# Three-stage network with quantised weights, masked multi-head attention and dense layers

A Trainium2 kernel in raw Bass, and a series of changes to it. Each change is traced through the code, then its result is given.

The kernel runs three blocks: `weights_block` quantises and transposes feed-forward weights, `head_attention_block` does 16-head masked attention over eight sequences, and `dense_block` runs the remaining layers. In the attention block GpSimd splits queries and keys into three bf16 parts, the sync engine stores them to DRAM and reloads them as the stacks `Qs` and `Ks`, whose 108 rows are 96 part rows, 9 mask rows and 3 rows for the score maximum. TensorE computes `row_scores` for the maxima and `column_scores` for the probabilities, ScalarE takes the exponentials, and VectorE does layer norm (except its power of -0.5, which GpSimd takes), maxima, normalisation and the residual. In that block each engine has its own program with a first body, a `Fori` loop and two closing bodies. Counting semaphores such as `b_pe`, `filled`, `maxrow`, `out_done` and `out_store` order the engines and the DMAs.

## The inputs

The reference program's inputs, by name, type and shape:

~~~text
x: float32 [8, 256, 512]
ctx_2048: float32 [8, 256, 512]
mask_Bx1x2048_fk1: float32 [8, 1, 512]
mask_BxSx4224_bf0: bool [8, 256, 1056]
L0_xattn_Wq: float32 [256, 256]
L0_xattn_bq: float32 [256]
L0_xattn_Wk: float32 [256, 256]
L0_xattn_bk: float32 [256]
L0_xattn_Wv: float32 [256, 256]
L0_xattn_bv: float32 [256]
L0_ffn_weight1: bfloat16 [1408, 512]
L0_ffn_weight2: bfloat16 [1408, 512]
L0_ffn_weight3: bfloat16 [512, 1408]
L1_xattn_wq: float32 [512, 512]
L1_xattn_wk: float32 [512, 512]
L1_xattn_wv: float32 [512, 512]
L1_xattn_wo: float32 [512, 512]
L1_ffn_w1: float32 [1408, 512]
L1_ffn_w2: float32 [1408, 512]
L1_ffn_w3: float32 [512, 1408]
~~~

## The kernel

This version passes the check below. Parts that the changes do not touch are left out, as marked.

~~~python
from contextlib import ExitStack
import concourse.bass as bass
from concourse import mybir
F32 = mybir.dt.float32
BF16 = mybir.dt.bfloat16
FP16 = mybir.dt.float16
ALU = mybir.AluOpType
ACT = mybir.ActivationFunctionType
AX = mybir.AxisListType
P = 128
B = 8
S = 256
D = 512
F = 1408
DK = D // P
SK = S // P
FK = F // P
HEADS = 16
HD = S // HEADS
G = 4
NG = HEADS // G
LN_EPS = 1e-5
NEG = 1.0e6
Q_PART = [0, 0, 0, 1, 1, 2]
K_PART = [0, 1, 2, 0, 1, 0]
MASK_ROW = len(Q_PART) * HD
MASK_ROWS = 9
MAX_ROW = MASK_ROW + MASK_ROWS
STACK = MAX_ROW + 3
LEVEL = [-1.0, -0.6953125, -0.5234375, -0.39453125, -0.28515625, -0.1845703125, -0.09130859375, 0.0,
         0.07958984375, 0.1611328125, 0.24609375, 0.337890625, 0.44140625, 0.5625, 0.72265625, 1.0]
FROM = [None, -0.84375, -0.60546875, -0.45703125, -0.337890625, -0.234375, -0.1376953125, -0.04541015625,
        0.0400390625, 0.12060546875, 0.2041015625, 0.29296875, 0.390625, 0.50390625, 0.64453125, 0.86328125]
QB = 64
BLOCKS = F * D // QB
BPP = BLOCKS // P
SP_P = 88
ROUND = 1.5 * 2.0 ** 23
XS = 1024.0
HS = 64.0
def wait(eng, sem, value):
    if isinstance(value, int) and value <= 0:
        return
    eng.wait_ge(sem, value)
class Carrier:
    def __init__(self, engine, junk):
        self.engine, self.junk, self.n = engine, junk, 0
    def __call__(self):
        self.n = self.n % (self.junk.shape[1] - 1) + 1
        self.engine.tensor_tensor(self.junk[:, self.n:self.n + 1], self.junk[:, 0:1], self.junk[:, 0:1], ALU.add)
class Chain:
    def __init__(self, eng, sem, base=0):
        self.eng, self.sem, self.base, self.n = eng, sem, base, 0
    def __call__(self, instruction):
        instruction.then_inc(self.sem, 1)
        self.n += 1
        self.eng.wait_ge(self.sem, self.base + self.n)
def make_tools(nc, ctx):
    def sb(name, shape, dt):
        return ctx.enter_context(nc.sbuf_tensor(name, shape, dt))
    def ps(name, shape, dt=F32):
        return ctx.enter_context(nc.psum_tensor(name, shape, dt))
    def sem(name):
        return ctx.enter_context(nc.semaphore(name))
    return sb, ps, sem
def weights_block(nc, keep, dram, A):
    with ExitStack() as ctx:
        sb, ps, sem = make_tools(nc, ctx)
# ... lines 69 to 127 left out
        def blocks_of(flat, w):
            return flat[w].rearrange("(i p j) -> p i j", p=P, j=width[w] // QB)
# ... lines 130 to 134 left out
        with nc.Block() as block:
            @block.sync
            def _(sp):
                sp.dma_start(mk[:], A["mask"].rearrange("b o t -> (b o) t")).then_inc(mask_in, 16)
                for w in range(3):
                    if w:
                        sp.wait_ge(peak_done, w)
                    sp.dma_start(wn[:].rearrange("p (i d) -> p i d", d=width[w]), nat[w]).then_inc(w_in, 16)
                    sp.wait_ge(peak_done, w + 1)
                    sp.dma_start(blocks_of(dram["peak"], w),
                                 peak[:, w, :].rearrange("p (i j) -> p i j", j=width[w] // QB)).then_inc(peak_out, 16)
                sp.wait_ge(peak_out, 48)
                sp.dma_start(pk[:], dram["peak"].rearrange("w (p j) -> p w j", p=SP_P)).then_inc(peak_in, 16)
                for w in range(3):
                    sp.wait_ge(scaled, w) if w else None
                    sp.dma_start(wn[:].rearrange("p (i d) -> p i d", d=width[w]), nat[w]).then_inc(w_in, 16)
                    if w == 0:
                        sp.wait_ge(rep_done, 1)
                        sp.dma_start(dram["rep"].rearrange("w (p j) -> p w j", p=SP_P), rp[:]).then_inc(rep_out, 16)
                        sp.wait_ge(rep_out, 16)
                        for v in range(3):
                            sp.dma_start(rep[:, v, :].rearrange("p (i j) -> p i j", j=width[v] // QB),
                                         blocks_of(dram["rep"], v)).then_inc(rep_in, 16)
                sp.wait_ge(mask_done, 1)
                sp.dma_start(dram["rowq"], rowq[:]).then_inc(mask_out, 16)
                sp.dma_start(dram["rowk"], rowk[:]).then_inc(mask_out, 16)
                sp.wait_ge(mask_out, 32)
            @block.gpsimd
            def _(pool):
                nc.gpsimd.memset(keep["identf"][:], 0.0).then_inc(const_a, 1)
                nc.gpsimd.memset(keep["identb"][:], 0.0).then_inc(const_a, 1)
                nc.gpsimd.memset(ones[:], 1.0).then_inc(const_b, 1)
                pool.wait_ge(const_a, 2)
                for t in (keep["identf"], keep["identb"]):
                    nc.gpsimd.affine_select(out=t[:], in_=t[:], compare_op=ALU.not_equal, fill=1.0, base=0,
                                            pattern=[[-1, P]], channel_multiplier=1).then_inc(const_b, 1)
            @block.scalar
            def _(act):
                for w in range(3):
                    act.wait_ge(tern, w) if w else None
                    act.dma_start(wf[:].rearrange("p (k f) -> p k f", k=flt[w].shape[1]), flt[w]).then_inc(wf_in, 16)
                    act.wait_ge(wf_in, 16 * (w + 1))
                    nc.scalar.activation(lo[:], wf[:], ACT.Abs,
                                         accum_out=asum[:, w:w + 1]).then_inc(abs_done, 1)
                for n, (w, k, i, m) in enumerate(jobs):
                    if n % 2 == 0:
                        act.wait_ge(turned, n + 1)
                        nc.scalar.activation(keep["f0"][w][:, k, P * i:P * (i + m)], pt[n % 2][:, 0:P * m],
                                             ACT.Copy).then_inc(turned_act, 1)
            @block.tensor
            def _(pe):
                pe.wait_ge(const_b, 3)
                for w in range(3):
                    pe.wait_ge(abs_done, w + 1)
                    nc.tensor.matmul(pm[:, w:w + 1], ones[:], asum[:, w:w + 1],
                                     start=True, stop=True).then_inc(gamma_pe, 1)
                pe.wait_ge(sum_done, 1)
                nc.tensor.matmul(pm[0:SP_P, 8:11], ones[0:SP_P, 0:SP_P], psum_[:],
                                 start=True, stop=True).then_inc(mean_pe, 1)
                for n, (w, k, i, m) in enumerate(jobs):
                    pe.wait_ge(wq_done, w + 1)
                    if n >= 2:
                        pe.wait_ge(turned_act if n % 2 == 0 else turned_dve, n // 2)
                    src = lo[:].rearrange("p (i d) -> p i d", d=width[w])
                    for e in range(m):
                        last = nc.tensor.transpose(pt[n % 2][:, P * e:P * (e + 1)],
                                                   src[:, i + e, P * k:P * (k + 1)], keep["identb"][:])
                    last.then_inc(turned, 1)
            @block.vector
            def _(dve):
# ... lines 205 to 207 left out
                step(nc.vector.memset(rowk[:, MASK_ROWS:MASK_ROWS + 3, :], 1.0))
                def parts(src, a, b, c):
                    step(nc.vector.tensor_copy(a, src))
                    step(nc.vector.tensor_tensor(mr[:], src, a, ALU.subtract))
# ... lines 212 to 236 left out
                step(nc.vector.reciprocal(rpeak[:], peak[:]))
                nc.vector.tensor_reduce(psum_[:], pk[:], AX.X, ALU.add).then_inc(sum_done, 1)
                dve.wait_ge(mean_pe, 1)
                step(nc.vector.tensor_scalar(mean[:], pm[0:SP_P, 8:11], 1.0 / BLOCKS, None, ALU.mult))
# ... lines 241 to 253 left out
                step(nc.vector.tensor_tensor(dq6, qs6, rq[:].unsqueeze(2).broadcast_to([SP_P, 6, QB]), ALU.mult))
                nc.vector.tensor_tensor(rp[:], dq[:], mean_b, ALU.add).then_inc(rep_done, 1)
                for w in range(3):
                    dve.wait_ge(w_in, 16 * (w + 4))
# ... lines 258 to 277 left out
                    for n, (v, k, i, m) in enumerate(jobs):
                        if v == w and n % 2 == 1:
                            dve.wait_ge(turned, n + 1)
                            nc.vector.tensor_copy(keep["f0"][w][:, k, P * i:P * (i + m)],
                                                  pt[n % 2][:, 0:P * m]).then_inc(turned_dve, 1)
                dve.wait_ge(turned_dve, len(jobs) // 2)
def head_attention_block(nc, keep, dram, A):
    with ExitStack() as ctx:
# ... lines 286 to 288 left out
        wv = sb("wv", [P, SK, S], F32)
        bq = sb("bq", [P, SK], F32)
        bq4 = sb("bq4", [P, SK], F32)
        bk = sb("bk", [P, SK], F32)
        bv = sb("bv", [P, S], F32)
        halfpow = sb("halfpow", [P, SK], F32)
        pjunk = sb("pjunk", [P, 64], F32)
        vjunk = sb("vjunk", [P, 64], F32)
        xin = sb("xin", [P, SK, D], F32)
        cx = sb("cx", [P, SK, D], F32)
        xres = sb("xres", [P, SK, D], F32)
        xout = sb("xout", [P, SK, D], F32)
        tgt = sb("tgt", [P, SK, D], F32)
        st = sb("st", [P, SK, 6], F32)
        mv = sb("mv", [P, SK, 2], F32)
# ... lines 304 to 319 left out
        U = sb("U", [P, D], F32)
        rs = sb("rs", [P, DK, G], F32)
        O = sb("O", [P, DK, S], F32)
# ... lines 323 to 332 left out
        maxrow = [sem(f"maxrow{i}") for i in range(NG)]
        x_t = A["x"].rearrange("b (k p) d -> b p k d", p=P)
        c_t = A["ctx"].rearrange("b (k p) d -> b p k d", p=P)
        x1_t = dram["x1"].rearrange("b (k p) d -> b p k d", p=P)
        m_row = A["mask"]
        m_col = A["mask"].rearrange("b o (k p) -> b p (o k)", p=P)
        FILL = 16 * (2 * len(Q_PART) + 2)
        LNCH = 3
        MISC = {
            (0, 0): [("q", 0, 1), ("k", 0, 1)], (0, 1): [("t", 3, -1)], (0, 2): [("nm", 1, 0)],
            (0, 3): [("o", 0, -1), ("o", 1, -1)],
            (1, 0): [("q", 1, 1), ("k", 1, 1)], (1, 1): [("t", 0, 0)], (1, 2): [("nm", 2, 0)],
            (2, 1): [("t", 1, 0)], (2, 2): [("nm", 3, 0)], (2, 3): [("v", 0, 1), ("v", 1, 1)],
            (3, 1): [("t", 2, 0)], (3, 2): [("nm", 0, 1)],
        }
        PROLOGUE = [("q", 0, 0), ("k", 0, 0), ("q", 1, 0), ("k", 1, 0), ("v", 0, 0), ("v", 1, 0), ("nm", 0, 0)]
        def emptied(job, b):
# ... lines 350 to 353 left out
            if kind == "v":
                return s["v_dve"], 2 * n + i + 1
            if kind == "t":
                return s["t_done"], 4 * n + i + 1
            if kind == "nm":
                return s["nm_act"], 4 * n + i + 1
            return s["out_done"], 2 * n + i + 1
        def present(job, first, last):
            return not (job[2] < 0 and first) and not (job[2] > 0 and last)
        steady = [j for k in sorted(MISC) for j in MISC[k]]
        def before(job, b, first, last):
            here = [j for j in steady if present(j, first, last)]
            at = here.index(job)
# ... lines 367 to 372 left out
        def over_sequences(eng, body):
            body(0, True, False, False)
            with eng.Fori(1, B - 2) as b:
                body(b, False, False, False)
            body(B - 2, False, False, True)
            body(B - 1, False, True, True)
        @block.sync
        def _(sp):
            for t, src in ((wq, "a0wqt"), (wk, "a0wkt"), (wv, "a0wvt")):
                sp.dma_start(t[:], A[src].rearrange("(k p) o -> p k o", p=P)).then_inc(s["w_in"], 16)
            for t, src in ((bq, "a0bq"), (bk, "a0bk")):
                sp.dma_start(t[:], A[src].rearrange("(k p) -> p k", p=P),
                             allow_slow_non_contiguous=True).then_inc(s["w_in"], 16)
            sp.dma_start(bv[:], A["a0bv"].partition_broadcast(P)).then_inc(s["w_in"], 16)
            def load_x(b):
                wait(sp, s["ln_done"], 2 * b)
                sp.dma_start(xin[:], x_t[b]).then_inc(s["x_in"], 16)
            def load_ctx(b):
                wait(sp, s["v_pe"], 2 * b)
                sp.dma_start(cx[:], c_t[b]).then_inc(s["cx_in"], 16)
            def load_msrc(b):
                wait(sp, s["vt_ready"], 4 * b)
                sp.dma_start(msrc[:], m_col[b], allow_slow_non_contiguous=True).then_inc(s["msrc_in"], 16)
            def load_mrow(b):
                wait(sp, s["mrow_read"], 4 * b)
                sp.dma_start(mrow[:], m_row[b, 0].partition_broadcast(P)).then_inc(s["mrow_in"], 16)
            def store_parts(b, ot):
                for n, to in enumerate((dram["q"], dram["k"])):
                    sp.wait_ge(s["q_pool"], 4 * b + 2 * ot + n + 1)
                    sp.dma_start(to[b, :, P * ot:P * (ot + 1), :].rearrange("r p t -> p r t"),
                                 qp[n][:]).then_inc(q_out[n], 16)
            def fill(b, g):
                wait(sp, s["b_pe"], 64 * b + 16 * (g + 1) - 64)
                stored = 16 * (2 * b + g // 2 + 1)
                sp.wait_ge(q_out[0], stored)
                sp.wait_ge(q_out[1], stored)
                for stack, part, src in ((Qs, Q_PART, "q"), (Ks, K_PART, "k")):
                    for r, m in enumerate(part):
                        sp.dma_start(stack[HD * r:HD * (r + 1), g, :, :],
                                     dram[src][b, m, 4 * HD * g:4 * HD * (g + 1), :].rearrange(
                                         "(h d) t -> d h t", d=HD)).then_inc(filled[g], 16)
                rq, rk = dram["rowq"][b], dram["rowk"][b]
                sp.dma_start(Qs[MASK_ROW:MAX_ROW, g, :, :],
                             rq.unsqueeze(1).broadcast_to([MASK_ROWS, G, D])).then_inc(filled[g], 16)
                sp.dma_start(Ks[MASK_ROW:STACK, g, :, :],
                             rk.unsqueeze(1).broadcast_to([MASK_ROWS + 3, G, D])).then_inc(filled[g], 16)
            def max_rows(b, g):
                sp.wait_ge(s["nm_act"], 4 * b + g + 1)
                for r in range(3):
                    sp.dma_start(Qs[MAX_ROW + r:MAX_ROW + r + 1, g, :, :],
                                 nrow[g % 2][G * r:G * (r + 1), :]).then_inc(maxrow[g], 16)
            load_x(0)
            load_mrow(0)
            load_ctx(0)
            load_msrc(0)
            load_x(1)
            for ot in range(2):
                store_parts(0, ot)
                fill(0, 2 * ot)
                fill(0, 2 * ot + 1)
            load_ctx(1)
            load_mrow(1)
            max_rows(0, 0)
            def body(b, first, last, ending):
                if not ending:
                    load_x(b + 2)
                if not last:
                    store_parts(b + 1, 0)
                    fill(b + 1, 0)
                if not first:
                    wait(sp, s["out_done"], 2 * b - 2)
                    sp.dma_start(xres[:], x_t[b - 1]).then_inc(s["xr_in"], 16)
                    sp.wait_ge(s["t_done"], 4 * b)
                sp.dma_start(mtgt[:], m_col[b], allow_slow_non_contiguous=True).then_inc(s["mtgt_in"], 16)
                max_rows(b, 1)
                if not first:
                    sp.wait_ge(s["out_done"], 2 * b)
                    sp.dma_start(x1_t[b - 1], xout[:]).then_inc(s["out_store"], 16)
                if not last:
                    store_parts(b + 1, 1)
                    fill(b + 1, 1)
                max_rows(b, 2)
                if not last:
                    fill(b + 1, 2)
                max_rows(b, 3)
                if not last:
                    load_msrc(b + 1)
                if not ending:
                    load_mrow(b + 2)
                    load_ctx(b + 2)
                if not last:
                    fill(b + 1, 3)
                    max_rows(b + 1, 0)
            over_sequences(sp, body)
            sp.dma_start(xres[:], x_t[B - 1]).then_inc(s["xr_in"], 16)
            sp.wait_ge(s["out_done"], 2 * B)
            sp.dma_start(x1_t[B - 1], xout[:]).then_inc(s["out_store"], 16)
            sp.wait_ge(s["out_store"], 16 * B)
        @block.tensor
        def _(pe):
            def misc(job, b, first, last):
                kind, i, ahead = job
                n = b + ahead
                prev, at = before(job, b, first, last)
                wait(pe, *emptied(prev, at))
                run(kind, i, n)
# ... lines 479 to 514 left out
            def row_scores(b, g, u):
                if u == 0:
                    pe.wait_ge(filled[g], FILL * (b + 1))
                wait(pe, s["max_done"], 64 * b + 16 * g + u - 3)
                j, tt = u // 4, u % 4
                nc.tensor.matmul(pA[tt][:], Qs[0:MAX_ROW, g, j, P * tt:P * (tt + 1)], Ks[0:MAX_ROW, g, j, :],
                                 start=True, stop=True).then_inc(s["a_pe"], 1)
            def column_scores(b, g, c, j):
                if c == 0 and j == 0:
                    pe.wait_ge(maxrow[g], 48 * (b + 1))
                wait(pe, s["exp_done"], 64 * b + 16 * g + 4 * c + j - 1)
                nc.tensor.matmul(pB[j % 2][:], Ks[:, g, j, P * c:P * (c + 1)], Qs[:, g, j, :],
                                 start=True, stop=True).then_inc(s["b_pe"], 1)
            def values(b, g, c):
                pe.wait_ge(s["exp_done"], 64 * b + 16 * g + 4 * c + 4)
                if c == 0:
# ... lines 531 to 547 left out
            for u in range(8):
                row_scores(0, 1, u)
            def body(b, first, last, ending):
                for g in range(NG):
                    for c in range(DK):
                        ahead = g + 1 if c < 2 else g + 2
                        nb, ng = (b, ahead) if ahead < NG else (b + 1, ahead - NG)
                        u0 = 8 + 4 * c if c < 2 else 4 * (c - 2)
                        for j in range(G):
                            column_scores(b, g, c, j)
                            if not (last and ahead >= NG):
                                row_scores(nb, ng, u0 + j)
                        jobs = [x for x in MISC.get((g, c), []) if present(x, first, last)]
                        if jobs:
                            misc(jobs[0], b, first, last)
                        if c:
                            values(b, g, c - 1)
                        elif g:
                            values(b, g - 1, DK - 1)
                        elif not first:
                            values(b - 1, NG - 1, DK - 1)
                        for x in jobs[1:]:
                            misc(x, b, first, last)
# ... lines 571 to 579 left out
        def _(act):
            def q_evac(b, i):
                for n, name in enumerate("qk"):
                    act.wait_ge(s["q_pe"], 4 * b + 2 * i + n + 1)
                    if n == 0:
                        act.wait_ge(s["bias"], 1)
                    wait(act, s["q_pool"], 4 * b + 2 * i + n - 1)
                    nc.scalar.activation(qf[n][:], pM[:], ACT.Identity, bias=(bq4 if n == 0 else bk)[:, i:i + 1],
                                         scale=0.25 if n == 0 else 1.0).then_inc(s["q_act"], 1)
            def nm_evac(b, g):
                act.wait_ge(s["nm_pe"], 4 * b + g + 1)
                if g >= 2:
                    act.wait_ge(maxrow[g - 2], 48 * (b + 1))
                else:
                    wait(act, maxrow[g + 2], 48 * b)
                nc.scalar.activation(nrow[g % 2][:], pM[0:3 * G, :], ACT.Copy).then_inc(s["nm_act"], 1)
            def exps(b, g, c):
                for j in range(G):
                    act.wait_ge(s["b_pe"], 64 * b + 16 * g + 4 * c + j + 1)
                    if j == 0:
                        wait(act, s["av_pe"], 16 * b + 4 * (g - 1) + c + 1)
                    nc.scalar.activation(prob[:, c, j, :], pB[j % 2][:], ACT.Exp).then_inc(s["exp_done"], 1)
            def av_evac(b, g):
                act.wait_ge(s["av_pe"], 16 * b + 4 * g + 4)
                wait(act, s["t_pe"], 4 * b + g)
                nc.scalar.activation(U[:], pV[:], ACT.Copy).then_inc(s["av_act"], 1)
            q_evac(0, 0)
            q_evac(0, 1)
            nm_evac(0, 0)
            def body(b, first, last, ending):
                for g in range(NG):
                    for c in range(DK):
                        exps(b, g, c)
                        if c == 0:
                            if g < 2 and not last:
                                q_evac(b + 1, g)
                            if g:
                                av_evac(b, g - 1)
                            elif not first:
                                av_evac(b - 1, NG - 1)
                        if c == 2:
                            if g < NG - 1:
                                nm_evac(b, g + 1)
                            elif not last:
                                nm_evac(b + 1, 0)
            over_sequences(act, body)
            av_evac(B - 1, NG - 1)
        @block.gpsimd
        def _(pool):
            carry = Carrier(nc.gpsimd, pjunk)
            nc.gpsimd.memset(halfpow[:], -0.5)
            nc.gpsimd.memset(pjunk[:], 0.0).then_inc(s["const_ln"], 1)
            nc.gpsimd.memset(vt[:], 0.0).then_inc(s["vt_zero"], 1)
            pool.wait_ge(s["vt_zero"], 1)
            nc.gpsimd.memset(vt[:, :, :, :, HD:HD + 1], 1.0).then_inc(s["vt_zero"], 1)
            pool.wait_ge(s["vt_zero"], 2)
            pool.wait_ge(s["const_ln"], 1)
            def ln_pow(b):
                pool.wait_ge(s["ln_var"], b + 1)
                wait(pool, s["ln_done"], 2 * b)
                nc.gpsimd.tensor_tensor(rstd[:], mv[:, :, 1], halfpow[:], ALU.pow).then_inc(s["ln_rstd"], 1)
            def split(b, i):
                for n in range(2):
# ... lines 643 to 645 left out
                    if i == 0 and n == 0:
                        pool.wait_ge(s["mrow_in"], 16 * (b + 1))
                    wait(pool, q_out[n], 16 * (2 * b + i))
                    wait(pool, s["q_pool"], e)
                    nc.gpsimd.tensor_tensor(qf[n][:], qf[n][:], mrow[:], ALU.mult).then_inc(s["mrow_read"], 1)
                    pool.wait_ge(s["mrow_read"], e + 1)
                    carry()
                    nc.gpsimd.tensor_scalar(qp[n][:, 0, :], qf[n][:], 1.0, 0.0, ALU.mult, ALU.add).then_inc(s["plch"], 1)
                    pool.wait_ge(s["plch"], 3 * e + 1)
                    nc.gpsimd.tensor_tensor(qr[:], qf[n][:], qp[n][:, 0, :], ALU.subtract).then_inc(s["plch"], 1)
                    pool.wait_ge(s["plch"], 3 * e + 2)
                    carry()
                    nc.gpsimd.tensor_scalar(qp[n][:, 1, :], qr[:], 1.0, 0.0, ALU.mult, ALU.add).then_inc(s["plch"], 1)
                    pool.wait_ge(s["plch"], 3 * e + 3)
                    nc.gpsimd.tensor_tensor(qp[n][:, 2, :], qr[:], qp[n][:, 1, :], ALU.subtract).then_inc(s["q_pool"], 1)
            def max_parts(b, g):
                e = 4 * b + g
                src = nmx[:, g % 2, :, :]
                pool.wait_ge(s["max_done"], 16 * (e + 1))
                wait(pool, s["nm_pe"], e)
                wait(pool, s["nmp_done"], e)
                carry()
                nc.gpsimd.tensor_scalar(nmp[:, 0], src, 1.0, 0.0, ALU.mult, ALU.add).then_inc(s["nm_a"], 1)
                pool.wait_ge(s["nm_a"], 3 * e + 1)
                nc.gpsimd.tensor_tensor(nmr[:], src, nmp[:, 0], ALU.subtract).then_inc(s["nm_a"], 1)
                pool.wait_ge(s["nm_a"], 3 * e + 2)
                carry()
                nc.gpsimd.tensor_scalar(nmp[:, 1], nmr[:], 1.0, 0.0, ALU.mult, ALU.add).then_inc(s["nm_a"], 1)
                pool.wait_ge(s["nm_a"], 3 * e + 3)
                nc.gpsimd.tensor_tensor(nmp[:, 2], nmr[:], nmp[:, 1], ALU.subtract).then_inc(s["nmp_done"], 1)
            def value_group(b, g):
                if g == 0:
                    pool.wait_ge(s["v_dve"], 2 * b + 2)
                    pool.wait_ge(s["msrc_in"], 16 * (b + 1))
                wait(pool, s["av_pe"], 16 * b + 4 * (g - 1))
                carry()
                for c in range(DK):
                    x = nc.gpsimd.tensor_scalar(vt[:, g % 2, c, :, 0:HD],
                                                vst[:, c, 4 * HD * g:4 * HD * (g + 1)].rearrange("p (j d) -> p j d", d=HD),
                                                msrc[:, c:c + 1], 1.0, ALU.mult, ALU.mult)
                    x.then_inc(s["vt_ready"] if c == DK - 1 else s["vcopy"], 1)
            ln_pow(0)
# ... lines 688 to 691 left out
            max_parts(0, 0)
            def body(b, first, last, ending):
                for g in range(NG):
                    if g < NG - 1:
                        value_group(b, g + 1)
                        max_parts(b, g + 1)
                    elif not last:
                        value_group(b + 1, 0)
                        max_parts(b + 1, 0)
                    if not last and g < 2:
                        split(b + 1, g)
                    if g == 2 and not ending:
                        ln_pow(b + 2)
            over_sequences(pool, body)
        @block.vector
        def _(dve):
            def ln_stats(b):
                dve.wait_ge(s["x_in"], 16 * (b + 1))
                for k in range(SK):
                    nc.vector.bn_stats(st[:, k, :], xin[:, k, :]).then_inc(s["ln_stat"], 1)
                for k in range(SK):
                    dve.wait_ge(s["ln_stat"], 4 * b + k + 1)
                    carry()
                    nc.vector.bn_aggr(mv[:, k, :], st[:, k, :]).then_inc(s["ln_stat"], 1)
                dve.wait_ge(s["ln_stat"], 4 * b + 4)
                nc.vector.tensor_scalar(mv[:, :, 1], mv[:, :, 1], LN_EPS, None, ALU.add).then_inc(s["ln_var"], 1)
            def ln_apply(b):
                dve.wait_ge(s["ln_rstd"], b + 1)
                wait(dve, s["q_pe"], 4 * b - 1)
                for k in range(SK):
                    nc.vector.tensor_scalar(tgt[:, k, :], xin[:, k, :], mv[:, k, 0:1], rstd[:, k:k + 1],
                                            ALU.subtract, ALU.mult).then_inc(s["ln_done"], 1)
# ... lines 724 to 737 left out
            def normalise(b, g):
# ... lines 739 to 742 left out
                t4 = pM[:].rearrange("p (t j c) -> p t j c", t=DK, c=32)
                nc.vector.reciprocal(rs[:], t4[:, :, :, HD]).then_inc(s["t_a"], 1)
                dve.wait_ge(s["t_a"], 2 * e + 1)
                nc.vector.tensor_tensor(rs[:], rs[:], mtgt[:].unsqueeze(2).broadcast_to([P, DK, G]),
# ... lines 747 to 749 left out
                    wait(dve, s["o_pe"], 2 * b)
                nc.vector.tensor_tensor(O[:, :, 4 * HD * g:4 * HD * (g + 1)].rearrange("p t (j d) -> p t j d", d=HD),
                                        t4[:, :, :, 0:HD], rs[:].unsqueeze(3).broadcast_to([P, DK, G, HD]),
                                        ALU.mult).then_inc(s["t_done"], 1)
            def residual(b):
                dve.wait_ge(s["xr_in"], 16 * (b + 1))
                wait(dve, s["out_store"], 16 * b)
                for i in range(SK):
                    dve.wait_ge(s["o_pe"], 2 * b + i + 1)
                    nc.vector.tensor_tensor(xout[:, i, :], pM[:], xres[:, i, :], ALU.add).then_inc(s["out_done"], 1)
            dve.wait_ge(s["w_in"], 96)
            carry = Carrier(nc.vector, vjunk)
            step0 = Chain(dve, s["dch"])
            step0(nc.vector.memset(vjunk[:], 0.0))
            nc.vector.tensor_scalar(bq4[:], bq[:], 0.25, None, ALU.mult).then_inc(s["bias"], 1)
            ln_stats(0)
            ln_apply(0)
            v_evac(0, 0)
            v_evac(0, 1)
            ln_stats(1)
            ln_apply(1)
            maxima(0, 0, 0, 16)
            maxima(0, 1, 0, 8)
            def body(b, first, last, ending):
                for g in range(NG):
                    for c in range(DK):
# ... lines 776 to 795 left out
            residual(B - 1)
def dense_block(nc, keep, dram, A, out):
    with ExitStack() as ctx:
        sb, ps, sem = make_tools(nc, ctx)
        wat = {n: sb("w1" + n, [P, DK, D], F32) for n in ("q", "k", "v", "o")}
        halfpow = sb("halfpow2", [P, 2], F32)
        vjunk = sb("vjunk2", [P, 64], F32)
        x = sb("x_res", [P, 2, SK, D], F32)
        xn = sb("x_norm", [P, SK, D], F32)
        st = sb("stats", [P, SK, 6], F32)
        mv = sb("meanvar", [P, SK, 2], F32)
        rstd = sb("rstd2", [P, SK], F32)
        xh = sb("xh", [P, DK, S], FP16)
# ... lines 809 to 841 left out
        UPS = [(f, min(2, FK - f)) for f in range(0, FK, 2)]
        def ups(l, h):
            return [("up", l, h, n) for n in range(len(UPS))]
        JOBS = (ups(0, 0) + [("turn", 0, 1, 0), ("down", 0, 0, 0)] + ups(0, 1)
# ... lines 846 to 851 left out
        N = len(JOBS)
        assert N % 4 == 0
        ACTS = {"up", "q", "k", "v", "s", "pt", "av", "turn"}
        DVES = {"up", "s", "down", "wo"}
# ... lines 856 to 859 left out
        A_PER = sum(acts(j) for j in JOBS)
        D_PER = sum(dves(j) for j in JOBS)
# ... lines 862 to 867 left out
        def dve_at(it, n):
            return D_PER * it + sum(dves(j) for j in JOBS[:n + 1]) + 1
# ... lines 870 to 890 left out
        def _(sp):
            for h in range(2):
                sp.dma_start(x[:, h], x_src[h]).then_inc(x_in[h], 16)
            for n in ("q", "k", "v", "o"):
                sp.dma_start(wat[n][:], A[f"a1w{n}t"].rearrange("(k p) e -> p k e", p=P)).then_inc(w_in, 16)
            def contexts(it, h):
                sp.dma_start(cn[h][:], c_src[2 * it + h]).then_inc(c_in[h], 16)
                sp.dma_start(ct[h][:], ct_src[2 * it + h]).then_inc(c_in[h], 16)
            def body(it, last=False):
                for h in range(2):
                    wait(sp, made, made_at(it, find("av", 1, h)) - N)
                    contexts(it, h)
                for h in range(2):
                    sp.wait_ge(dve_did, dve_at(it, find("down", 2, h)) - (last and h == 1))
                    sp.dma_start(o_dst[2 * it + h], x[:, h]).then_inc(x_out[h], 16)
                    sp.wait_ge(x_out[h], 16 * (it + 1))
                    if not last:
                        sp.dma_start(x[:, h], x_src[2 * it + 2 + h]).then_inc(x_in[h], 16)
            body(0)
            with sp.Fori(1, B // 2 - 1) as it:
                body(it)
            body(B // 2 - 1, True)
        @block.tensor
        def _(pe):
# ... lines 915 to 936 left out
            def product(it, job, ps_):
# ... lines 938 to 962 left out
                if kind in "qk":
                    if kind == "q":
                        pe.wait_ge(act_did, turn_count("act", it, 1, h))
                    for e in range(DK):
                        for k in range(DK):
# ... lines 968 to 1011 left out
            def body(it, last=False):
                for n, job in enumerate(JOBS):
                    if last and job == ("turn", 0, 0, 0):
                        continue
                    free(it, n)
                    if job[0] == "turn":
                        idx = ln_index(it, job[1], job[2]) + (6 if job[1:3] == (0, 0) else 0)
                        y = turn(it, job[1], job[2], bank[n % 4], 2 * idx + 2)
                    else:
                        y = product(it, job, bank[n % 4])
                    y.then_inc(made, 1)
# ... lines 1023 to 1026 left out
        @block.scalar
        def _(act):
            def part(it, n, job, count):
                kind, l, h, i = job
                src = bank[n % 4]
                act.wait_ge(made, count)
                flat = src[:].rearrange("p a b -> p (a b)")
                if kind == "turn":
                    if l == 1:
                        wait(act, made, made_at(it, find("v", 1, 1)) - N if h == 0 else made_at(it, find("v", 1, 0)))
                        y = nc.scalar.activation(xt[:].rearrange("p k t -> p (k t)"), flat, ACT.Copy)
                    else:
                        y = nc.scalar.activation(xh[:].rearrange("p k t -> p (k t)"), flat, ACT.Copy, scale=XS)
                elif kind == "up":
                    m = UPS[i][1]
                    wait(act, dve_did, dve_at(it, n) - 1)
                    y = nc.scalar.activation(th[:, 0:m, :], src[:, 0:m, 0:S], ACT.Tanh, scale=0.5 / XS)
                elif kind in ("q", "k", "v", "pt", "av"):
                    dst = {"q": qt, "k": kt, "v": v[h], "pt": pT, "av": oT}[kind]
                    y = nc.scalar.activation(dst[:].rearrange("p a b -> p (a b)"), flat, ACT.Copy)
                else:
                    act.wait_ge(dve_did, dve_at(it, n))
                    for t in range(SK):
                        y = nc.scalar.activation(pr[h][:, t, :], src[:, t, :], ACT.Exp, bias=bias[:, t:t + 1],
                                                 scale=float(D) ** -0.5, accum_out=rsum[h][:, t:t + 1])
                        if t < SK - 1:
                            y.then_inc(chain_a, 1)
                y.then_inc(act_did, 1)
            part(0, N - 2, JOBS[N - 2], 1)
            def body(it, last=False):
                for n, job in enumerate(JOBS):
                    if acts(job) and not (last and job == ("turn", 0, 0, 0)):
                        part(it, n, job, made_at(it, n))
            body(0)
            with act.Fori(1, B // 2 - 1) as it:
                body(it)
            body(B // 2 - 1, True)
        @block.gpsimd
        def _(pool):
            nc.gpsimd.memset(halfpow[:], -0.5).then_inc(const, 1)
            pool.wait_ge(const, 1)
            def power(n):
                pool.wait_ge(ln_var, n + 1)
                wait(pool, ln_done, 2 * n)
                nc.gpsimd.tensor_tensor(rstd[:], mv[:, :, 1], halfpow[:], ALU.pow).then_inc(ln_rstd, 1)
            power(0)
            with pool.Fori(1, 3 * B) as n:
                power(n)
        @block.vector
        def _(dve):
            def norm(it, l, h, step):
                idx = ln_index(it, l, h)
                if l == 0:
                    dve.wait_ge(x_in[h], 16 * (it + 1))
                for k in range(SK):
                    x_ = nc.vector.bn_stats(st[:, k, :], x[:, h, k, :])
                step(x_)
                carry()
                for k in range(SK):
                    x_ = nc.vector.bn_aggr(mv[:, k, :], st[:, k, :])
                step(x_)
                nc.vector.tensor_scalar(mv[:, :, 1], mv[:, :, 1], LN_EPS, None, ALU.add).then_inc(ln_var, 1)
                dve.wait_ge(ln_rstd, idx + 1)
                order = [(0, 0), (0, 1), (1, 0), (1, 1), (2, 0), (2, 1)]
# ... lines 1091 to 1095 left out
                for k in range(SK):
                    nc.vector.tensor_scalar(xn[:, k, :], x[:, h, k, :], mv[:, k, 0:1], rstd[:, k:k + 1],
                                            ALU.subtract, ALU.mult).then_inc(ln_done, 1)
            def part(it, n, job, count, acount, step):
                kind, l, h, i = job
                src = bank[n % 4]
# ... lines 1102 to 1128 left out
                elif kind == "down":
                    dve.wait_ge(made, count)
                    s_ = 0.5 / (XS * XS) if l == 0 else 1.0 / HS
                    nc.vector.scalar_tensor_tensor(x[:, h].rearrange("p a b -> p (a b)"), flat, s_,
                                                   x[:, h].rearrange("p a b -> p (a b)"), ALU.mult,
                                                   ALU.add).then_inc(dve_did, 1)
                elif kind == "s":
                    dve.wait_ge(made, count)
# ... lines 1137 to 1140 left out
                    step(nc.vector.reciprocal(rinv[:], rsum[h][:]))
                    for t in range(SK):
                        y = nc.vector.scalar_tensor_tensor(x[:, h, t, :], src[:, t, :], rinv[:, t:t + 1], x[:, h, t, :],
                                                           ALU.mult, ALU.add)
                    y.then_inc(dve_did, 1)
                    dve.wait_ge(dve_did, dve_at(it, n))
            carry = Carrier(nc.vector, vjunk)
            start = Chain(dve, chain)
            start(nc.vector.memset(vjunk[:], 0.0))
            norm(0, 0, 0, start)
            part(0, N - 2, JOBS[N - 2], 1, 1, start)
            norm(0, 0, 1, start)
            lead = start.n
            def body(it, last=False, base=None):
                step = Chain(dve, chain, base)
                for n, job in enumerate(JOBS):
                    if not dves(job) or (last and job == ("turn", 0, 0, 0)):
                        continue
                    skipped = last and n == N - 1
                    part(it, n, job, made_at(it, n) - skipped, act_at(it, n), step)
                    kind, l, h, _ = job
                    if kind in ("down", "wo") and l < 2:
                        dve.wait_ge(dve_did, dve_at(it, n))
                        norm(it, l + 1, h, step)
                    elif kind == "down" and not last:
                        norm(it + 1, 0, h, step)
                return step.n
# ... lines 1168 to 1171 left out
def build(nc, A, out, stop_after=3):
    dram = {
        "peak": nc.dram_tensor("scr_peak", (3, BLOCKS), F32, kind="Internal").ap(),
        "rep": nc.dram_tensor("scr_rep", (3, BLOCKS), BF16, kind="Internal").ap(),
        "rowq": nc.dram_tensor("scr_rowq", (B, MASK_ROWS, D), BF16, kind="Internal").ap(),
        "rowk": nc.dram_tensor("scr_rowk", (B, MASK_ROWS + 3, D), BF16, kind="Internal").ap(),
        "q": nc.dram_tensor("scr_q", (B, 3, S, D), BF16, kind="Internal").ap(),
        "k": nc.dram_tensor("scr_k", (B, 3, S, D), BF16, kind="Internal").ap(),
        "x1": nc.dram_tensor("scr_x1", (B, S, D), F32, kind="Internal").ap(),
# ... lines 1181 to 1193 left out
_INS = {
# ... lines 1195 to 1197 left out
}
_TURNED = {
    "ctxt": "ctx_2048", "a0wqt": "L0_xattn_Wq", "a0wkt": "L0_xattn_Wk", "a0wvt": "L0_xattn_Wv",
    "a1wqt": "L1_xattn_wq", "a1wkt": "L1_xattn_wk", "a1wvt": "L1_xattn_wv", "a1wot": "L1_xattn_wo",
    "f1w1t": "L1_ffn_w1", "f1w2t": "L1_ffn_w2", "f1w3t": "L1_ffn_w3",
}
def kernel(**inputs):
    import numpy as np
    import concourse.bacc as bacc
    from concourse.bass_utils import run_bass_kernel_spmd
    nc = bacc.Bacc("TRN2", target_bir_lowering=False, num_devices=1)
    arrays, A = {}, {}
    for name, of in list(_INS.items()) + list(_TURNED.items()):
        a = np.asarray(inputs[of])
        if name in _TURNED:
            a = np.swapaxes(a, -1, -2)
        a = np.ascontiguousarray(a)
        arrays[f"in_{name}"] = a
        A[name] = nc.dram_tensor(f"in_{name}", a.shape, mybir.dt.from_np(a.dtype), kind="ExternalInput").ap()
    out = nc.dram_tensor("out_x", (B, S, D), F32, kind="ExternalOutput").ap()
    build(nc, A, out)
    r = run_bass_kernel_spmd(nc, [arrays], core_ids=[0])
    return r.results[0]["out_x"]
~~~

## The check

Each version is built for the chip and then run in the instruction-level simulator with its race detector on. The run must end, and the outputs must be finite and agree with the reference within bounds. A version can fail by a data race (a PSUM bank conflict among them), a semaphore race, a deadlock, NaN or inf, wrong values, a read of memory that it has not written, or a refusal by the build. The simulator fills memory that was never written with NaN and refuses most reads of bytes that still belong to an earlier tile.

## Change 1, to the kernel above

~~~diff
--- before.py
+++ after.py
@@ -336,7 +336,7 @@
         x1_t = dram["x1"].rearrange("b (k p) d -> b p k d", p=P)
         m_row = A["mask"]
         m_col = A["mask"].rearrange("b o (k p) -> b p (o k)", p=P)
-        FILL = 16 * (2 * len(Q_PART) + 2)
+        FILL = 16 * 8
         LNCH = 3
         MISC = {
             (0, 0): [("q", 0, 1), ("k", 0, 1)], (0, 1): [("t", 3, -1)], (0, 2): [("nm", 1, 0)],
@@ -406,11 +406,16 @@
                 stored = 16 * (2 * b + g // 2 + 1)
                 sp.wait_ge(q_out[0], stored)
                 sp.wait_ge(q_out[1], stored)
-                for stack, part, src in ((Qs, Q_PART, "q"), (Ks, K_PART, "k")):
-                    for r, m in enumerate(part):
-                        sp.dma_start(stack[HD * r:HD * (r + 1), g, :, :],
-                                     dram[src][b, m, 4 * HD * g:4 * HD * (g + 1), :].rearrange(
-                                         "(h d) t -> d h t", d=HD)).then_inc(filled[g], 16)
+                r = 0
+                for m in (3, 2, 1):
+                    rows = slice(HD * r, HD * (r + m))
+                    of = slice(4 * HD * g, 4 * HD * (g + 1))
+                    part = dram["q"][b, Q_PART[r], of, :].rearrange("(d h) t -> d (h t)", d=HD)
+                    parts = dram["k"][b, 0:m, of, :].rearrange("r (d h) t -> r d (h t)", d=HD)
+                    sp.dma_start(Qs[rows, g, :, :].rearrange("p h t -> p (h t)"),
+                                 part.unsqueeze(0).broadcast_to([m, HD, G * D])).then_inc(filled[g], 16)
+                    sp.dma_start(Ks[rows, g, :, :].rearrange("p h t -> p (h t)"), parts).then_inc(filled[g], 16)
+                    r += m
                 rq, rk = dram["rowq"][b], dram["rowk"][b]
                 sp.dma_start(Qs[MASK_ROW:MAX_ROW, g, :, :],
                              rq.unsqueeze(1).broadcast_to([MASK_ROWS, G, D])).then_inc(filled[g], 16)
@@ -432,29 +437,26 @@
                 fill(0, 2 * ot + 1)
             load_ctx(1)
             load_mrow(1)
-            max_rows(0, 0)
             def body(b, first, last, ending):
+                if not first:
+                    wait(sp, s["out_done"], 2 * b - 2)
+                    sp.dma_start(xres[:], x_t[b - 1]).then_inc(s["xr_in"], 16)
                 if not ending:
                     load_x(b + 2)
                 if not last:
                     store_parts(b + 1, 0)
                     fill(b + 1, 0)
                 if not first:
-                    wait(sp, s["out_done"], 2 * b - 2)
-                    sp.dma_start(xres[:], x_t[b - 1]).then_inc(s["xr_in"], 16)
                     sp.wait_ge(s["t_done"], 4 * b)
                 sp.dma_start(mtgt[:], m_col[b], allow_slow_non_contiguous=True).then_inc(s["mtgt_in"], 16)
-                max_rows(b, 1)
                 if not first:
                     sp.wait_ge(s["out_done"], 2 * b)
                     sp.dma_start(x1_t[b - 1], xout[:]).then_inc(s["out_store"], 16)
                 if not last:
                     store_parts(b + 1, 1)
                     fill(b + 1, 1)
-                max_rows(b, 2)
                 if not last:
                     fill(b + 1, 2)
-                max_rows(b, 3)
                 if not last:
                     load_msrc(b + 1)
                 if not ending:
@@ -462,7 +464,6 @@
                     load_ctx(b + 2)
                 if not last:
                     fill(b + 1, 3)
-                    max_rows(b + 1, 0)
             over_sequences(sp, body)
             sp.dma_start(xres[:], x_t[B - 1]).then_inc(s["xr_in"], 16)
             sp.wait_ge(s["out_done"], 2 * B)
@@ -521,7 +522,7 @@
                                  start=True, stop=True).then_inc(s["a_pe"], 1)
             def column_scores(b, g, c, j):
                 if c == 0 and j == 0:
-                    pe.wait_ge(maxrow[g], 48 * (b + 1))
+                    pe.wait_ge(maxrow[g], 16 * (b + 1))
                 wait(pe, s["exp_done"], 64 * b + 16 * g + 4 * c + j - 1)
                 nc.tensor.matmul(pB[j % 2][:], Ks[:, g, j, P * c:P * (c + 1)], Qs[:, g, j, :],
                                  start=True, stop=True).then_inc(s["b_pe"], 1)
@@ -589,10 +590,12 @@
             def nm_evac(b, g):
                 act.wait_ge(s["nm_pe"], 4 * b + g + 1)
                 if g >= 2:
-                    act.wait_ge(maxrow[g - 2], 48 * (b + 1))
+                    act.wait_ge(maxrow[g - 2], 16 * (b + 1))
                 else:
-                    wait(act, maxrow[g + 2], 48 * b)
+                    wait(act, maxrow[g + 2], 16 * b)
                 nc.scalar.activation(nrow[g % 2][:], pM[0:3 * G, :], ACT.Copy).then_inc(s["nm_act"], 1)
+                act.wait_ge(s["nm_act"], 4 * b + g + 1)
+                act.dma_start(Qs[MAX_ROW:MAX_ROW + 3, g, :, :], nrow[g % 2][:]).then_inc(maxrow[g], 16)
             def exps(b, g, c):
                 for j in range(G):
                     act.wait_ge(s["b_pe"], 64 * b + 16 * g + 4 * c + j + 1)
@@ -1201,6 +1204,14 @@
     "a1wqt": "L1_xattn_wq", "a1wkt": "L1_xattn_wk", "a1wvt": "L1_xattn_wv", "a1wot": "L1_xattn_wo",
     "f1w1t": "L1_ffn_w1", "f1w2t": "L1_ffn_w2", "f1w3t": "L1_ffn_w3",
 }
+_HEAD_INNER = ("a0bq", "a0bk", "a0wqt", "a0wkt")
+def laid_out(name, a):
+    import numpy as np
+    if name in _TURNED:
+        a = np.swapaxes(a, -1, -2)
+    if name in _HEAD_INNER:
+        a = a.reshape(a.shape[:-1] + (NG, G, HD)).swapaxes(-1, -2).reshape(a.shape)
+    return np.ascontiguousarray(a)
 def kernel(**inputs):
     import numpy as np
     import concourse.bacc as bacc
@@ -1208,10 +1219,7 @@
     nc = bacc.Bacc("TRN2", target_bir_lowering=False, num_devices=1)
     arrays, A = {}, {}
     for name, of in list(_INS.items()) + list(_TURNED.items()):
-        a = np.asarray(inputs[of])
-        if name in _TURNED:
-            a = np.swapaxes(a, -1, -2)
-        a = np.ascontiguousarray(a)
+        a = laid_out(name, np.asarray(inputs[of]))
         arrays[f"in_{name}"] = a
         A[name] = nc.dram_tensor(f"in_{name}", a.shape, mybir.dt.from_np(a.dtype), kind="ExternalInput").ap()
     out = nc.dram_tensor("out_x", (B, S, D), F32, kind="ExternalOutput").ap()
~~~

The change permutes the query and key weights so fill loads the Qs and Ks parts in six wider DMAs, issues the maximum rows as one DMA from nm_evac, and moves the xres load earlier. Two things are to be checked: whether the merged loads keep every Qs row paired with its Ks row, and whether nm_evac's DMA into Qs follows all earlier column_scores reads of that group.

`HD` is 16, so the loop over `m` in `(3, 2, 1)` starts at `r` = 0, 3 and 5 and covers stack rows 0–47, 48–79 and 80–95. `Q_PART[r]` gives parts 0, 1 and 2, repeated 3, 2 and 1 times; `0:m` gives key parts 0, 1, 2, then 0, 1, then 0. That is `Q_PART` against `K_PART`, entry by entry. `laid_out` moves feature (h, d) of each group to `d * G + h` on both sides, and `"(d h) t -> d (h t)"` reads it back. Six loads plus two mask loads add 128, which is `FILL`.

`column_scores` raises `b_pe` 16 times per group. ACT reaches `nm_evac(b, g + 1)` after `exps(b, g, 2)`, which waits for 64b + 16g + 12; the previous sequence's reads of that group end at 64b + 16g - 32. `nm_evac(b + 1, 0)` follows a wait for 64b + 60, and its reads end at 64b + 16. Matmuls complete in program order (the Trainium skill, "TensorE: Matmul & The Clock Gate"), so those reads precede the DMA.

Verdict: it passes the check.

Result: the version passed the check.

## Change 2, on top of change 1

This one passes the check and is taken as given; a later change starts from it.

~~~diff
--- before.py
+++ after.py
@@ -421,11 +421,6 @@
                              rq.unsqueeze(1).broadcast_to([MASK_ROWS, G, D])).then_inc(filled[g], 16)
                 sp.dma_start(Ks[MASK_ROW:STACK, g, :, :],
                              rk.unsqueeze(1).broadcast_to([MASK_ROWS + 3, G, D])).then_inc(filled[g], 16)
-            def max_rows(b, g):
-                sp.wait_ge(s["nm_act"], 4 * b + g + 1)
-                for r in range(3):
-                    sp.dma_start(Qs[MAX_ROW + r:MAX_ROW + r + 1, g, :, :],
-                                 nrow[g % 2][G * r:G * (r + 1), :]).then_inc(maxrow[g], 16)
             load_x(0)
             load_mrow(0)
             load_ctx(0)
~~~

## Change 3, to the kernel above

~~~diff
--- before.py
+++ after.py
@@ -42,12 +42,8 @@
     if isinstance(value, int) and value <= 0:
         return
     eng.wait_ge(sem, value)
-class Carrier:
-    def __init__(self, engine, junk):
-        self.engine, self.junk, self.n = engine, junk, 0
-    def __call__(self):
-        self.n = self.n % (self.junk.shape[1] - 1) + 1
-        self.engine.tensor_tensor(self.junk[:, self.n:self.n + 1], self.junk[:, 0:1], self.junk[:, 0:1], ALU.add)
+def carry(engine, junk):
+    engine.tensor_tensor(junk[:], junk[:], junk[:], ALU.add)
 class Chain:
     def __init__(self, eng, sem, base=0):
         self.eng, self.sem, self.base, self.n = eng, sem, base, 0
@@ -292,8 +288,8 @@
         bk = sb("bk", [P, SK], F32)
         bv = sb("bv", [P, S], F32)
         halfpow = sb("halfpow", [P, SK], F32)
-        pjunk = sb("pjunk", [P, 64], F32)
-        vjunk = sb("vjunk", [P, 64], F32)
+        pjunk = sb("pjunk", [P, 1], F32)
+        vjunk = sb("vjunk", [P, 1], F32)
         xin = sb("xin", [P, SK, D], F32)
         cx = sb("cx", [P, SK, D], F32)
         xres = sb("xres", [P, SK, D], F32)
@@ -626,7 +622,6 @@
             av_evac(B - 1, NG - 1)
         @block.gpsimd
         def _(pool):
-            carry = Carrier(nc.gpsimd, pjunk)
             nc.gpsimd.memset(halfpow[:], -0.5)
             nc.gpsimd.memset(pjunk[:], 0.0).then_inc(s["const_ln"], 1)
             nc.gpsimd.memset(vt[:], 0.0).then_inc(s["vt_zero"], 1)
@@ -649,12 +644,12 @@
                     wait(pool, s["q_pool"], e)
                     nc.gpsimd.tensor_tensor(qf[n][:], qf[n][:], mrow[:], ALU.mult).then_inc(s["mrow_read"], 1)
                     pool.wait_ge(s["mrow_read"], e + 1)
-                    carry()
+                    carry(nc.gpsimd, pjunk)
                     nc.gpsimd.tensor_scalar(qp[n][:, 0, :], qf[n][:], 1.0, 0.0, ALU.mult, ALU.add).then_inc(s["plch"], 1)
                     pool.wait_ge(s["plch"], 3 * e + 1)
                     nc.gpsimd.tensor_tensor(qr[:], qf[n][:], qp[n][:, 0, :], ALU.subtract).then_inc(s["plch"], 1)
                     pool.wait_ge(s["plch"], 3 * e + 2)
-                    carry()
+                    carry(nc.gpsimd, pjunk)
                     nc.gpsimd.tensor_scalar(qp[n][:, 1, :], qr[:], 1.0, 0.0, ALU.mult, ALU.add).then_inc(s["plch"], 1)
                     pool.wait_ge(s["plch"], 3 * e + 3)
                     nc.gpsimd.tensor_tensor(qp[n][:, 2, :], qr[:], qp[n][:, 1, :], ALU.subtract).then_inc(s["q_pool"], 1)
@@ -664,12 +659,12 @@
                 pool.wait_ge(s["max_done"], 16 * (e + 1))
                 wait(pool, s["nm_pe"], e)
                 wait(pool, s["nmp_done"], e)
-                carry()
+                carry(nc.gpsimd, pjunk)
                 nc.gpsimd.tensor_scalar(nmp[:, 0], src, 1.0, 0.0, ALU.mult, ALU.add).then_inc(s["nm_a"], 1)
                 pool.wait_ge(s["nm_a"], 3 * e + 1)
                 nc.gpsimd.tensor_tensor(nmr[:], src, nmp[:, 0], ALU.subtract).then_inc(s["nm_a"], 1)
                 pool.wait_ge(s["nm_a"], 3 * e + 2)
-                carry()
+                carry(nc.gpsimd, pjunk)
                 nc.gpsimd.tensor_scalar(nmp[:, 1], nmr[:], 1.0, 0.0, ALU.mult, ALU.add).then_inc(s["nm_a"], 1)
                 pool.wait_ge(s["nm_a"], 3 * e + 3)
                 nc.gpsimd.tensor_tensor(nmp[:, 2], nmr[:], nmp[:, 1], ALU.subtract).then_inc(s["nmp_done"], 1)
@@ -678,7 +673,7 @@
                     pool.wait_ge(s["v_dve"], 2 * b + 2)
                     pool.wait_ge(s["msrc_in"], 16 * (b + 1))
                 wait(pool, s["av_pe"], 16 * b + 4 * (g - 1))
-                carry()
+                carry(nc.gpsimd, pjunk)
                 for c in range(DK):
                     x = nc.gpsimd.tensor_scalar(vt[:, g % 2, c, :, 0:HD],
                                                 vst[:, c, 4 * HD * g:4 * HD * (g + 1)].rearrange("p (j d) -> p j d", d=HD),
@@ -711,7 +706,7 @@
                     nc.vector.bn_stats(st[:, k, :], xin[:, k, :]).then_inc(s["ln_stat"], 1)
                 for k in range(SK):
                     dve.wait_ge(s["ln_stat"], 4 * b + k + 1)
-                    carry()
+                    carry(nc.vector, vjunk)
                     nc.vector.bn_aggr(mv[:, k, :], st[:, k, :]).then_inc(s["ln_stat"], 1)
                 dve.wait_ge(s["ln_stat"], 4 * b + 4)
                 nc.vector.tensor_scalar(mv[:, :, 1], mv[:, :, 1], LN_EPS, None, ALU.add).then_inc(s["ln_var"], 1)
@@ -758,7 +753,6 @@
                     dve.wait_ge(s["o_pe"], 2 * b + i + 1)
                     nc.vector.tensor_tensor(xout[:, i, :], pM[:], xres[:, i, :], ALU.add).then_inc(s["out_done"], 1)
             dve.wait_ge(s["w_in"], 96)
-            carry = Carrier(nc.vector, vjunk)
             step0 = Chain(dve, s["dch"])
             step0(nc.vector.memset(vjunk[:], 0.0))
             nc.vector.tensor_scalar(bq4[:], bq[:], 0.25, None, ALU.mult).then_inc(s["bias"], 1)
@@ -799,7 +793,7 @@
         sb, ps, sem = make_tools(nc, ctx)
         wat = {n: sb("w1" + n, [P, DK, D], F32) for n in ("q", "k", "v", "o")}
         halfpow = sb("halfpow2", [P, 2], F32)
-        vjunk = sb("vjunk2", [P, 64], F32)
+        vjunk = sb("vjunk2", [P, 1], F32)
         x = sb("x_res", [P, 2, SK, D], F32)
         xn = sb("x_norm", [P, SK, D], F32)
         st = sb("stats", [P, SK, 6], F32)
@@ -1081,7 +1075,7 @@
                 for k in range(SK):
                     x_ = nc.vector.bn_stats(st[:, k, :], x[:, h, k, :])
                 step(x_)
-                carry()
+                carry(nc.vector, vjunk)
                 for k in range(SK):
                     x_ = nc.vector.bn_aggr(mv[:, k, :], st[:, k, :])
                 step(x_)
@@ -1144,7 +1138,6 @@
                                                            ALU.mult, ALU.add)
                     y.then_inc(dve_did, 1)
                     dve.wait_ge(dve_did, dve_at(it, n))
-            carry = Carrier(nc.vector, vjunk)
             start = Chain(dve, chain)
             start(nc.vector.memset(vjunk[:], 0.0))
             norm(0, 0, 0, start)
~~~

The change replaces the Carrier class, which wrote rotating columns of a junk buffer, with a function carry that adds a one-column buffer to itself in place. Two things are to be checked: whether successive carries on vjunk in ln_stats and norm are separated by waits that cover the earlier one, and whether the same holds for pjunk across value_group, max_parts and split.

`SK` is 2, and in `ln_stats(0)` the two `bn_stats` raise `ln_stat` to 1 and 2. The next loop issues a wait for 1, a carry and `bn_aggr`, then a wait for 2, a carry and `bn_aggr`. The new `carry` reads and writes the only column of `vjunk` and raises no semaphore. The wait for 2 is met by the second `bn_stats`, which stands ahead of the first carry. The second carry therefore reads `vjunk` with nothing ordering it after the first carry's write. Both add 0.0 to 0.0, so on a chip a stale read gives the same zero. In `norm`, the `step(x_)` after `bn_aggr` covers its carry.

`pjunk` holds a second fault: after `value_group`'s carry, `max_parts` waits on `max_done`, `nm_pe` and the previous `nmp_done`, not on `vt_ready`, before its own carry. The `vjunk` conflict is met first, because Pool's `ln_pow(0)` waits for `ln_var`, raised behind both carries of `ln_stats(0)`.

Verdict: it fails with a data race.

Result: the version failed with a data race.

~~~text
RaceCondition: Single-core race (core 0)
READ(vjunk) without proper synchronization with prior op WRITE(vjunk) which is DVE instruction #163, but this READ is only synchronized with DVE instructions through #162.
Prior Instruction I-4800 : DVE TensorTensor wait:S[ln_stat]>=1 out=[dt.float32@vjunk_set:[[1, 128], [1, 1]]] in=[dt.float32@vjunk_set:[[1, 128], [1, 1]], dt.float32@vjunk_set:[[1, 128], [1, 1]]] op=AluOpType.add 
Current Instruction I-4803 : DVE TensorTensor wait:S[ln_stat]>=2 out=[dt.float32@vjunk_set:[[1, 128], [1, 1]]] in=[dt.float32@vjunk_set:[[1, 128], [1, 1]], dt.float32@vjunk_set:[[1, 128], [1, 1]]] op=AluOpType.add 
~~~

## Change 4, on top of change 2

~~~diff
--- before.py
+++ after.py
@@ -294,6 +294,7 @@
         halfpow = sb("halfpow", [P, SK], F32)
         pjunk = sb("pjunk", [P, 64], F32)
         vjunk = sb("vjunk", [P, 64], F32)
+        start_junk = sb("start_junk", [P, 2], F32)
         xin = sb("xin", [P, SK, D], F32)
         cx = sb("cx", [P, SK, D], F32)
         xres = sb("xres", [P, SK, D], F32)
@@ -357,7 +358,7 @@
                 return s["t_done"], 4 * n + i + 1
             if kind == "nm":
                 return s["nm_act"], 4 * n + i + 1
-            return s["out_done"], 2 * n + i + 1
+            return s["out_done"], 2 * n + i + 2
         def present(job, first, last):
             return not (job[2] < 0 and first) and not (job[2] > 0 and last)
         steady = [j for k in sorted(MISC) for j in MISC[k]]
@@ -434,7 +435,7 @@
             load_mrow(1)
             def body(b, first, last, ending):
                 if not first:
-                    wait(sp, s["out_done"], 2 * b - 2)
+                    wait(sp, s["out_done"], 2 * b - 1)
                     sp.dma_start(xres[:], x_t[b - 1]).then_inc(s["xr_in"], 16)
                 if not ending:
                     load_x(b + 2)
@@ -445,7 +446,7 @@
                     sp.wait_ge(s["t_done"], 4 * b)
                 sp.dma_start(mtgt[:], m_col[b], allow_slow_non_contiguous=True).then_inc(s["mtgt_in"], 16)
                 if not first:
-                    sp.wait_ge(s["out_done"], 2 * b)
+                    sp.wait_ge(s["out_done"], 2 * b + 1)
                     sp.dma_start(x1_t[b - 1], xout[:]).then_inc(s["out_store"], 16)
                 if not last:
                     store_parts(b + 1, 1)
@@ -461,9 +462,9 @@
                     fill(b + 1, 3)
             over_sequences(sp, body)
             sp.dma_start(xres[:], x_t[B - 1]).then_inc(s["xr_in"], 16)
-            sp.wait_ge(s["out_done"], 2 * B)
+            sp.wait_ge(s["out_done"], 2 * B + 1)
             sp.dma_start(x1_t[B - 1], xout[:]).then_inc(s["out_store"], 16)
-            sp.wait_ge(s["out_store"], 16 * B)
+            sp.wait_ge(s["out_store"], 16 * B + 16)
         @block.tensor
         def _(pe):
             def misc(job, b, first, last):
@@ -751,7 +752,7 @@
                                         ALU.mult).then_inc(s["t_done"], 1)
             def residual(b):
                 dve.wait_ge(s["xr_in"], 16 * (b + 1))
-                wait(dve, s["out_store"], 16 * b)
+                dve.wait_ge(s["out_store"], 16 * b + 16)
                 for i in range(SK):
                     dve.wait_ge(s["o_pe"], 2 * b + i + 1)
                     nc.vector.tensor_tensor(xout[:, i, :], pM[:], xres[:, i, :], ALU.add).then_inc(s["out_done"], 1)
@@ -759,6 +760,8 @@
             carry = Carrier(nc.vector, vjunk)
             step0 = Chain(dve, s["dch"])
             step0(nc.vector.memset(vjunk[:], 0.0))
+            nc.vector.memset(start_junk[:, 0:1], 0.0).then_inc(s["out_done"], 1)
+            nc.vector.memset(start_junk[:, 1:2], 0.0).then_inc(s["out_store"], 16)
             nc.vector.tensor_scalar(bq4[:], bq[:], 0.25, None, ALU.mult).then_inc(s["bias"], 1)
             ln_stats(0)
             ln_apply(0)
~~~

The change starts out_done at one and out_store at sixteen through two memsets of start_junk, and raises the waits on both semaphores by those amounts. Two things are to be checked: whether every out_done wait, including those before the xres load and in emptied, names the same residual step as before, and whether the VectorE increment of out_store combines correctly with those of the x1_t stores.

The first memset makes `out_done` one, so step i of `residual(n)` leaves it at 2n + i + 2, the value `emptied` now returns. The `xres` load in `body(b)` waits for `2 * b - 1`, which is step 1 of `residual(b - 2)`, the last earlier reader of `xres`; for b = 1 the memset alone meets it. The store of `x1_t[b - 1]` waits for `2 * b + 1`, step 1 of `residual(b - 1)`, and the last store waits for `2 * B + 1`. Each threshold rose by one, so each names its former step.

`out_store` starts at 16 and gains 16 per store. `residual(b)` waits for 16b + 16, the memset and b stores, and the memset stands ahead of it on the same queue. A store is issued only after `residual(b - 1)`, which had passed 16b, so one store at a time is outstanding. Its partial count stays below the next threshold; the full 16 marks landed data, as the Trainium skill's page "DMA: Bandwidth & Descriptors" states.

Verdict: it passes the check.

Result: the version passed the check.
